# Earlier start of the feed-forward stage in the per-iteration step schedule of a raw-semaphore transformer layer kernel

A Trainium2 kernel in raw Bass, reviewed for correctness before it was run.

## The reference

~~~python
import numpy as np
import jax
import jax.numpy as jnp
def _softmax(x, axis=-1):
    return jax.nn.softmax(x, axis=axis)
def _gelu(x):
    return jax.nn.gelu(x, approximate=True)
def _silu(x):
    return jax.nn.silu(x)
def _sigmoid(x):
    return jax.nn.sigmoid(x)
def _layernorm(x, axis=-1, eps=1e-05):
    m = jnp.mean(x, axis=axis, keepdims=True)
    v = jnp.var(x, axis=axis, keepdims=True)
    return (x - m) / jnp.sqrt(v + eps)
def _scatter_add(tgt, idx, src, axis=0):
    return tgt.at[idx].add(src)
def _segment_sum(src, seg, n):
    return jax.ops.segment_sum(src, seg, n)
kernel_name = 'mk_seq_preln_d1_jaxref_r4_818c5d'
def setup_inputs(seed: int=0):
    np.random.seed(seed)
    _w = jnp.asarray
    def _L0_attn_setup():
        import jax, jax.numpy as jnp
        import numpy as np
        import math
        H = 16
        N_EMBD = 256
        EPS = 1e-05
        key = jax.random.key(seed)
        ks = jax.random.split(key, 6)
        B, T, C = (2, 512, 256)
        x = jax.random.normal(ks[0], (B, T, C), dtype=jnp.float32)
        s = 0.02
        Wq = jax.random.normal(ks[1], (C, N_EMBD), dtype=jnp.float32) * s
        Wk = jax.random.normal(ks[2], (C, N_EMBD), dtype=jnp.float32) * s
        Wv = jax.random.normal(ks[3], (C, N_EMBD), dtype=jnp.float32) * s
        Wo = jax.random.normal(ks[4], (N_EMBD, C), dtype=jnp.float32) * s
        return {'x': x, 'Wq': Wq, 'bq': jnp.zeros((N_EMBD,), jnp.float32), 'Wk': Wk, 'bk': jnp.zeros((N_EMBD,), jnp.float32), 'Wv': Wv, 'bv': jnp.zeros((N_EMBD,), jnp.float32), 'Wo': Wo, 'bo': jnp.zeros((C,), jnp.float32), 'gamma': jnp.ones((C,), jnp.float32), 'beta': jnp.zeros((C,), jnp.float32)}
    _L0_attn_in = _L0_attn_setup()
    def _L0_ffn_setup():
        import jax, jax.numpy as jnp
        import numpy as np
        import math
        D_IN = 256
        FEATURES = (1024, 1024, 256)
        BATCH, SEQ = (8, 512)
        def _conn_dense(kernel_bool, x):
            w = jnp.where(kernel_bool, jnp.float32(1.0), jnp.float32(-1.0))
            return x @ w
        key = jax.random.key(seed)
        kx, kk0, kk1, kk2 = jax.random.split(key, 4)
        x = jax.random.normal(kx, (BATCH, SEQ, D_IN), dtype=jnp.float32)
        k0 = jax.random.randint(kk0, (2 * D_IN, FEATURES[0]), 0, 2).astype(jnp.bool_)
        k1 = jax.random.randint(kk1, (FEATURES[0], FEATURES[1]), 0, 2).astype(jnp.bool_)
        k2 = jax.random.randint(kk2, (FEATURES[1], FEATURES[2]), 0, 2).astype(jnp.bool_)
        s0 = jnp.asarray(1.0 / math.sqrt(2 * D_IN), dtype=jnp.float32)
        s1 = jnp.asarray(1.0 / math.sqrt(FEATURES[0]), dtype=jnp.float32)
        s2 = jnp.asarray(1.0 / math.sqrt(FEATURES[1]), dtype=jnp.float32)
        return {'x': x, 'k0': k0, 'k1': k1, 'k2': k2, 's0': s0, 's1': s1, 's2': s2}
    _L0_ffn_in = _L0_ffn_setup()
    _d = {'L0_attn_x': _L0_attn_in['x'], 'L0_attn_Wq': _L0_attn_in['Wq'], 'L0_attn_bq': _L0_attn_in['bq'], 'L0_attn_Wk': _L0_attn_in['Wk'], 'L0_attn_bk': _L0_attn_in['bk'], 'L0_attn_Wv': _L0_attn_in['Wv'], 'L0_attn_bv': _L0_attn_in['bv'], 'L0_attn_Wo': _L0_attn_in['Wo'], 'L0_attn_bo': _L0_attn_in['bo'], 'L0_attn_gamma': _L0_attn_in['gamma'], 'L0_attn_beta': _L0_attn_in['beta'], 'L0_ffn_k0': _L0_ffn_in['k0'], 'L0_ffn_k1': _L0_ffn_in['k1'], 'L0_ffn_k2': _L0_ffn_in['k2'], 'L0_ffn_s0': _L0_ffn_in['s0'], 'L0_ffn_s1': _L0_ffn_in['s1'], 'L0_ffn_s2': _L0_ffn_in['s2']}
    _x0 = _d['L0_attn_x']
    _d['L0_attn_x'] = jax.random.normal(jax.random.fold_in(jax.random.key(seed), 1), (16, 512, 256), dtype=_x0.dtype)
    del _x0
    return _d
def reference(L0_attn_x, L0_attn_Wq, L0_attn_bq, L0_attn_Wk, L0_attn_bk, L0_attn_Wv, L0_attn_bv, L0_attn_Wo, L0_attn_bo, L0_attn_gamma, L0_attn_beta, L0_ffn_k0, L0_ffn_k1, L0_ffn_k2, L0_ffn_s0, L0_ffn_s1, L0_ffn_s2):
    def _L0_attn_ref(x, Wq, bq, Wk, bk, Wv, bv, Wo, bo, gamma, beta):
        import jax, jax.numpy as jnp
        import numpy as np
        import math
        H = 16
        N_EMBD = 256
        EPS = 1e-05
        B, T, _ = x.shape
        Dh = N_EMBD // H
        def split_heads(y):
            return y.reshape(B, T, H, Dh).transpose(0, 2, 1, 3)
        q = split_heads(x @ Wq + bq)
        k = split_heads(x @ Wk + bk)
        v = split_heads(x @ Wv + bv)
        att = jnp.einsum('bhtd,bhsd->bhts', q, k) * (1.0 / math.sqrt(Dh))
        causal = jnp.tril(jnp.ones((T, T), dtype=bool))
        att = jnp.where(causal[None, None], att, -jnp.inf)
        att = jax.nn.softmax(att, axis=-1)
        o = jnp.einsum('bhts,bhsd->bhtd', att, v)
        o = o.transpose(0, 2, 1, 3).reshape(B, T, N_EMBD)
        y = o @ Wo + bo
        mu = jnp.mean(y, axis=-1, keepdims=True)
        var = jnp.var(y, axis=-1, keepdims=True)
        return (y - mu) * jax.lax.rsqrt(var + EPS) * gamma + beta
    def _L0_ffn_ref(x, k0, k1, k2, s0, s1, s2):
        import jax, jax.numpy as jnp
        import numpy as np
        import math
        D_IN = 256
        FEATURES = (1024, 1024, 256)
        BATCH, SEQ = (8, 512)
        def _conn_dense(kernel_bool, x):
            w = jnp.where(kernel_bool, jnp.float32(1.0), jnp.float32(-1.0))
            return x @ w
        h = jnp.concatenate([x, -x], axis=-1)
        h = s0 * _conn_dense(k0, h)
        h = jax.nn.relu(h) * 2
        h = s1 * _conn_dense(k1, h)
        h = jax.nn.relu(h) * 2
        h = s2 * _conn_dense(k2, h)
        return h
    x = L0_attn_x
    x = x + _L0_attn_ref(_layernorm(x, axis=-1), L0_attn_Wq, L0_attn_bq, L0_attn_Wk, L0_attn_bk, L0_attn_Wv, L0_attn_bv, L0_attn_Wo, L0_attn_bo, L0_attn_gamma, L0_attn_beta)
    x = x + _L0_ffn_ref(_layernorm(x, axis=-1), L0_ffn_k0, L0_ffn_k1, L0_ffn_k2, L0_ffn_s0, L0_ffn_s1, L0_ffn_s2)
    return x
_drawn_inputs = setup_inputs
def setup_inputs(seed=0):
    import zlib
    import numpy as np
    out = dict(_drawn_inputs(seed))
    spreads = {'L0_attn_bq': (0.0, 0.8),
     'L0_attn_bk': (0.0, 0.8),
     'L0_attn_bv': (0.0, 0.1),
     'L0_attn_bo': (0.0, 0.1),
     'L0_attn_gamma': (1.0, 0.2),
     'L0_attn_beta': (0.0, 0.1)}
    factors = {'L0_attn_Wq': 6.756, 'L0_attn_Wk': 6.378}
    for name, (base, spread) in spreads.items():
        noise = np.random.default_rng([zlib.crc32(name.encode()), seed]).standard_normal(out[name].shape)
        drawn = base * np.exp(spread * noise) if base else spread * noise
        out[name] = jnp.asarray(drawn.astype(out[name].dtype))
    for name, factor in factors.items():
        out[name] = (out[name] * factor).astype(out[name].dtype)
    return out
~~~

## The kernel before

This version passed the check below.

~~~python
import concourse.bass as bass
from concourse import mybir
from contextlib import ExitStack
P = 128
def layer_kernel(nc, x, Wq, bq, Wk, bk, Wv, bv, Wo, bo, gamma, beta, k0, k1, k2, s0, s1, s2, out):
    f32, bf16, f16, u8 = mybir.dt.float32, mybir.dt.bfloat16, mybir.dt.float16, mybir.dt.uint8
    ALU, ACT, AX = mybir.AluOpType, mybir.ActivationFunctionType, mybir.AxisListType
    B, T, C = x.shape
    H = 16
    D = C // H
    F = k1.shape[0]
    EPS = 1e-5
    NT = T // P
    KC = C // P
    KF = F // P
    HT = H // KC
    SLOT_Q = (0, 0, 1, 1, 0, 2)
    SLOT_K = (0, 1, 0, 1, 2, 0)
    ROWS_QK = 16 * len(SLOT_Q)
    ROWS_SHIFT = ROWS_QK + 3
    QB = ((3,), (2, 0), (1,))
    NU = H * len(QB)
    NS = (H // 2) * NT
    NG = H // 4
    NC_USES = 2 + 2 * KF + 2
    H2_SCALE = 1.0 / 16.0
    LOOP0, LOOP1 = 3, 15
    xv = x.rearrange("b (n p) c -> b p n c", p=P)
    ov = out.rearrange("b (n p) c -> b p n c", p=P)
    ctx = ExitStack()
    with ctx:
        def place(h):
            return (h % HT) * KC + h // HT
        def sb(name, shape, dt):
            return ctx.enter_context(nc.sbuf_tensor(name, shape, dt))
        def sem(name):
            return ctx.enter_context(nc.semaphore(name))
        ident = sb("ident", [P, P], f32)
        identh = sb("identh", [P, P], bf16)
        causal = sb("causal", [P, T], bf16)
        wqk = sb("wqk", [P, 4, KC, P], f32)
        wv = sb("wv", [P, KC, C], f32)
        wo = sb("wo", [P, KC, C], f32)
        bqk = sb("bqk", [P, 4], f32)
        rows = sb("rows", [P, 4, C], f32)
        bv_r, bo_r, gamma_r, beta_r = (rows[:, n, :] for n in range(4))
        w0 = sb("w0", [P, KC, F], f16)
        w1 = sb("w1", [P, KF, F], f16)
        w2 = sb("w2", [P, KF, C], f16)
        sc = sb("sc", [P, 16], f32)
        neghalf = sb("neghalf", [P, NT], f32)
        x_in = sb("x_in", [P, NT, C], f32)
        resid = sb("resid", [P, T], f32)
        qS = [sb(f"qS{n}", [P, H, T], bf16) for n in range(2)]
        kS = [sb(f"kS{n}", [P, H, T], bf16) for n in range(2)]
        vv = [sb(f"vv{n}", [P, NT, H, D, 2], f32) for n in range(2)]
        rowmax = sb("rowmax", [P, NT, H], f32)
        negr = resid[:, 0:NT * H].rearrange("p (n h) -> p n h", n=NT)
        mparts = sb("mparts", [P, NT, 3 * H], bf16)
        mT = sb("mT", [2 * 3 * H, NT // 2, P], bf16)
        probs = [sb(f"probs{n}", [P, 4, T], f32) for n in range(2)]
        osum = [sb(f"osum{n}", [P, T], f32) for n in range(2)]
        asum = sb("asum", [P, 2, KC, T], f32)
        att, sums = asum[:, 0], asum[:, 1]
        y = sb("y", [P, NT, C], f32)
        x1 = [sb(f"x1_{n}", [P, NT, C], f32) for n in range(2)]
        zT = [sb(f"zT{n}", [P, KC, T], f16) for n in ("h", "l")]
        h1 = [sb(f"h1{n}", [P, KF, T], f16) for n in ("h", "l")]
        h2 = [sb(f"h2{n}", [P, KF, T], f16) for n in ("h", "l")]
        xnT = h1[0][:, 0:2 * KC, :].rearrange("p a t -> p (a t)").bitcast(f32).rearrange("p (k t) -> p k t", k=KC)
        halves = [h[:, :, :].bitcast(bf16).rearrange("p (n t) c -> p n t c", t=KC) for h in h1]
        parts = [[halves[1][:, 0], halves[1][:, 1], halves[1][:, 2]],
                 [halves[1][:, 3], halves[0][:, 2], halves[0][:, 3]]]
        k1_raw = h2[0][:, :, :].rearrange("p a t -> p (a t)").bitcast(u8)[:, 0:KF * F].rearrange("p (k f) -> p k f", k=KF)
        h2l_raw = h2[1][:, :, :].rearrange("p a t -> p (a t)").bitcast(u8)
        k0_raw = h2l_raw[:, 0:2 * KC * F].rearrange("p (k f) -> p k f", k=2 * KC)
        k2_raw = h2l_raw[:, 2 * KC * F:2 * KC * F + KF * C].rearrange("p (k c) -> p k c", k=KF)
        wq_raw = att[:, :, 0:C]
        wk_raw = sums[:, :, 0:C]
        psA = ctx.enter_context(nc.psum_tensor("psA", [P, 2, T], f32))
        psB = ctx.enter_context(nc.psum_tensor("psB", [P, 2, T], f32))
        psV = ctx.enter_context(nc.psum_tensor("psV", [P, T], f32))
        psC = ctx.enter_context(nc.psum_tensor("psC", [P, 3, T], f32))
        s_wraw = sem("wq_wk_loaded")
        s_wts = sem("weights_loaded")
        s_kraw = sem("ffn_bits_loaded")
        s_ones = sem("ones_under_k")
        s_scl = sem("scalars_loaded")
        s_zero = sem("pool_cleared")
        s_const = sem("constants_ready")
        s_wqk = sem("wqk_ready")
        s_sgn = sem("signs_ready")
        s_sgs = sem("signs_steps")
        s_w0d = sem("w0_difference")
        s_wffn = sem("ffn_weights_ready")
        s_x = sem("x_loaded")
        s_xT = sem("xT_in_psum")
        s_xnT = sem("xnT_ready")
        s_qk = sem("qk_in_psum")
        s_hi = sem("qk_high_ready")
        s_r1 = sem("qk_rest_ready")
        s_mid = sem("qk_mid_ready")
        s_lo = sem("qk_low_ready")
        s_stack = [sem(f"stacked_{w}") for w in "qk"]
        s_vps = sem("v_in_psum")
        s_v = sem("v_ready")
        s_s = sem("scores_in_psum")
        s_max = sem("max_taken")
        s_seen = sem("waits_apart")
        s_mstep = sem("max_part_steps")
        s_mparts = sem("max_parts_ready")
        s_mTps = sem("maxT_in_psum")
        s_mT = sem("maxT_ready")
        s_shift = sem("shift_rows_loaded")
        s_st = sem("scoresT_in_psum")
        s_exp = sem("exp_done")
        s_tri = sem("probs_masked")
        s_pv = sem("pv_done")
        s_o = sem("pv_copied")
        s_pack = [sem(f"packed{n}") for n in range(2)]
        s_rec = sem("sums_inverted")
        s_att = sem("attention_divided")
        s_res = sem("residual_loaded")
        s_xb = sem("residual_plus_beta")
        s_wo = sem("wo_in_psum")
        s_y = sem("y_ready")
        s_yg = sem("y_times_gamma")
        s_x1 = sem("x1_ready")
        s_c = sem("ffn_in_psum")
        s_ch = sem("ffn_high_ready")
        s_cl = sem("ffn_bank_read")
        s_out = sem("out_stored")
        class Norm:
            def __init__(self, tag):
                self.stats = sb(f"stats_{tag}", [P, NT, 6], f32)
                self.mv = sb(f"mv_{tag}", [P, NT, 2], f32)
                self.ve = sb(f"ve_{tag}", [P, NT], f32)
                self.rstd = sb(f"rstd_{tag}", [P, NT], f32)
                self.s_stats, self.s_mv, self.s_ve, self.s_rstd, self.s_out = (
                    sem(f"{tag}_{w}") for w in ("stats", "mean_var", "var_eps", "rstd", "normed"))
        ln1, lny, ln2 = Norm("ln1"), Norm("lny"), Norm("ln2")
        block = ctx.enter_context(nc.Block())
        def past(row, first=0):
            return not isinstance(row, int) or row > first
        def run(eng, iteration):
            for i in range(LOOP0):
                iteration(i, i % 2)
            with eng.Fori(LOOP0, LOOP1 - 1, 2) as i:
                iteration(i, LOOP0 % 2, True)
                iteration(i + 1, (LOOP0 + 1) % 2, True)
            for i in range(LOOP1, B + 3):
                iteration(i, i % 2)
        def stages(i, looped):
            def row(n):
                return n if looped or 0 <= n < B else None
            return row(i), row(i - 1), row(i - 2), row(i - 3), row(i + 1)
        SUB, FFN_START, S_START = 4, 5, 7
        STEPS = SUB * NS
        PIECES = KF * KC + KF * KF
        def spread(step, total, first, last):
            def upto(n):
                return min(total, max(0, -(-(n - first) * total // (last - first))))
            return range(upto(step), upto(step + 1))
        def s_units(step):
            return spread(step, NU, SUB * S_START, STEPS)
        def ffn_pieces(step):
            return spread(step, PIECES, SUB * FFN_START, STEPS - SUB)
        def ffn_done(step):
            ends = [KC * (m + 1) - 1 for m in range(KF)] + [KC * KF + KF * (m + 1) - 1 for m in range(KF)]
            return [2 + ends.index(n) for n in ffn_pieces(step) if n in ends]
        def c_bank(u):
            return psC[:, 2 if u == NC_USES - 1 else u % 3, :]
        @block.sync
        def _(sp):
            sp.dma_start(x_in[:, :, :], xv[0]).then_inc(s_x, 16)
            sp.dma_start(wq_raw, Wq.rearrange("(k p) n -> p k n", p=P)).then_inc(s_wraw, 16)
            sp.dma_start(wk_raw, Wk.rearrange("(k p) n -> p k n", p=P)).then_inc(s_wraw, 16)
            for n, s in enumerate((s0, s1, s2)):
                sp.dma_start(sc[:, n:n + 1], s.partition_broadcast(P)).then_inc(s_scl, 16)
            with nc.allow_non_contiguous_dma(reason="biases to partitions in (d, head) order"):
                for j in range(4):
                    b = (bq, bk)[j // 2]
                    src = b[(j % 2) * P:(j % 2 + 1) * P].rearrange("(h d o) -> d h o", d=D, o=1)
                    sp.dma_start(bqk[:, j:j + 1], src).then_inc(s_wts, 16)
            sp.dma_start(wv[:, :, :], Wv.rearrange("(k p) n -> p k n", p=P)).then_inc(s_wts, 16)
            for n, r in enumerate((bv, bo, gamma, beta)):
                sp.dma_start(rows[:, n, :], r.partition_broadcast(P)).then_inc(s_wts, 16)
            sp.dma_start(wo[:, :, :], Wo.rearrange("(k p) n -> p k n", p=P)).then_inc(s_wts, 16)
            sp.dma_start(k0_raw, k0.rearrange("(k p) f -> p k f", p=P)).then_inc(s_kraw, 16)
            sp.dma_start(k1_raw, k1.rearrange("(k p) f -> p k f", p=P)).then_inc(s_kraw, 16)
            sp.dma_start(k2_raw, k2.rearrange("(k p) c -> p k c", p=P)).then_inc(s_kraw, 16)
            def stack(a, par, kind):
                dst, slots = (qS, kS)[kind][par], (SLOT_Q, SLOT_K)[kind]
                for part in range(3):
                    sp.wait_ge((s_hi, s_mid, s_lo)[part], 4 * a + 2 * kind + 2)
                    for n in range(len(slots)):
                        if slots[n] == part:
                            sp.dma_start(dst[16 * n:16 * n + 16, :, :],
                                         parts[kind][part]).then_inc(s_stack[kind], 16)
            def pack(b, g):
                sp.wait_ge(s_o, NG * b + g + 1)
                r = (g % 2) * 64
                sp.dma_start(asum[r:r + 64, :, g // 2, :], osum[g % 2][:, :]).then_inc(s_pack[g % 2], 16)
            def store(c, par, n):
                sp.wait_ge(s_cl, NC_USES * c + NC_USES - 1 + n)
                sp.dma_start(ov[c][:, 2 * n:2 * n + 2, :], x1[par][:, 2 * n:2 * n + 2, :]).then_inc(s_out, 16)
            def iteration(i, par, looped=False):
                a, b, c, cr, an = stages(i, looped)
                if a is not None:
                    stack(a, par, 0)
                if b is not None:
                    sp.wait_ge(s_mT, b + 1)
                    dst = qS[1 - par][ROWS_QK:ROWS_SHIFT, :, :].rearrange("r h (n e q) -> r e h n q", e=2, q=P)
                    for e in range(2):
                        sp.dma_start(dst[:, e], mT[3 * H * e:3 * H * (e + 1), :, :]).then_inc(s_shift, 16)
                if a is not None:
                    stack(a, par, 1)
                if cr is not None:
                    store(cr, 1 - par, 1)
                if b is not None:
                    if past(b, 1):
                        sp.wait_ge(s_out, 32 * (b - 1))
                    sp.dma_start(x1[1 - par][:, :, :], xv[b]).then_inc(s_res, 16)
                if an is not None:
                    sp.wait_ge(s_xT, 2 * an)
                    sp.dma_start(x_in[:, :, :], xv[an]).then_inc(s_x, 16)
                if b is not None:
                    for g in range(NG):
                        pack(b, g)
                if c is not None:
                    store(c, par, 0)
            run(sp, iteration)
            sp.wait_ge(s_out, 32 * B)
        @block.gpsimd
        def _(pool):
            pool.memset(ident[:, :], 0.0)
            pool.memset(identh[:, :], 0.0)
            pool.memset(causal[:, :], 0.0)
            pool.memset(neghalf[:, :], -0.5).then_inc(s_zero, 1)
            pool.wait_ge(s_zero, 1)
            for m in (ident, identh):
                pool.affine_select(out=m[:, :], in_=m[:, :], compare_op=ALU.not_equal, fill=1.0, base=0,
                                   pattern=[[-1, P]], channel_multiplier=1)
            diag = causal[:, T - P:T]
            pool.affine_select(out=diag, in_=diag, compare_op=ALU.is_ge, fill=-3.0e38, base=0,
                               pattern=[[-1, P]], channel_multiplier=1).then_inc(s_const, 1)
            def rstd(ln, row):
                pool.wait_ge(ln.s_ve, row + 1)
                pool.tensor_tensor(ln.rstd[:, :], ln.ve[:, :], neghalf[:, :], ALU.pow).then_inc(ln.s_rstd, 1)
            rstd(ln1, 0)
            pool.wait_ge(ln1.s_rstd, 1)
            for n in range(2):
                pool.memset(kS[n][ROWS_QK:ROWS_SHIFT, :, :], 1.0).then_inc(s_ones, 1)
                pool.wait_ge(s_ones, n + 1)
            pool.wait_ge(s_kraw, 16 * 3)
            pool.wait_ge(s_sgn, 1)
            for k in range(KF):
                pool.tensor_scalar(w1[:, k, :], k1_raw[:, k, :], sc[:, 5:6], sc[:, 6:7], ALU.mult, ALU.add)
            pool.tensor_scalar(w2[:, :, :], k2_raw, 2.0, -1.0, ALU.mult, ALU.add).then_inc(s_wffn, 1)
            def triangle(b, s):
                j, pr = s // 2, s % 2
                pool.wait_ge(s_exp, NS * b + s + 1)
                pool.sem_inc(s_seen, 1)
                p = probs[j % 2][:, 2 * pr:2 * pr + 2, 0:P]
                pool.affine_select(out=p, in_=p, compare_op=ALU.is_ge, fill=0.0, base=0,
                                   pattern=[[0, 2], [1, P]], channel_multiplier=-1).then_inc(s_tri, 1)
            def iteration(i, par, looped=False):
                a, b, c, cr, an = stages(i, looped)
                if c is not None:
                    rstd(lny, c)
                    rstd(ln2, c)
                for s in range(NS):
                    if b is not None:
                        triangle(b, s)
                    if b is not None and s == 20:
                        pool.wait_ge(s_res, 16 * (b + 1))
                        pool.tensor_tensor(x1[1 - par][:, :, :], x1[1 - par][:, :, :],
                                           beta_r[:, None, :].to_broadcast([P, NT, C]), ALU.add).then_inc(s_xb, 1)
                    if s == 16 and an is not None:
                        rstd(ln1, an)
            run(pool, iteration)
        @block.scalar
        def _(act):
            act.wait_ge(s_wts, 16 * 10)
            def qk_high(a, j):
                act.wait_ge(s_qk, 4 * a + j + 1)
                if past(a):
                    act.wait_ge(s_stack[j // 2], 96 * a)
                act.activation(parts[j // 2][0][:, j % 2, :], psA[:, j % 2, :], ACT.Identity,
                               bias=bqk[:, j:j + 1]).then_inc(s_hi, 1)
            def ffn_high(c, u):
                act.wait_ge(s_c, NC_USES * c + u + 1)
                if u < 2:
                    act.activation(zT[0][:, u, :], c_bank(u), ACT.Copy).then_inc(s_ch, 1)
                else:
                    h = (h1 if u < 2 + KF else h2)[0]
                    act.activation(h[:, (u - 2) % KF, :], c_bank(u), ACT.Relu).then_inc(s_ch, 1)
            def exp(b, s):
                g, kb, pr = s // 8, (s % 8) // 2, s % 2
                j, n = s // 2, T - P * kb
                act.wait_ge(s_st, NS * b + s + 1)
                if past(b) or j > 1:
                    act.wait_ge(s_pv, (NS // 2) * b + j - 1)
                act.activation(probs[j % 2][:, 2 * pr:2 * pr + 2, 0:n], psB[:, :, 0:n], ACT.Exp,
                               scale=D ** -0.5).then_inc(s_exp, 1)
            def pv_copy(b, g):
                act.wait_ge(s_pv, (NS // 2) * b + 4 * g + 4)
                if past(b) or g > 1:
                    act.wait_ge(s_pack[g % 2], 16 * (2 * b + g // 2))
                act.activation(osum[g % 2][:, :], psV[:, :], ACT.Copy).then_inc(s_o, 1)
            def iteration(i, par, looped=False):
                a, b, c, cr, an = stages(i, looped)
                if a is not None:
                    for k in range(KC):
                        act.wait_ge(s_xT, 2 * a + k + 1)
                        act.activation(xnT[:, k, :], psA[:, k, :], ACT.Copy).then_inc(s_xnT, 1)
                    qk_high(a, 0)
                    qk_high(a, 1)
                if b is not None:
                    act.wait_ge(s_mTps, b + 1)
                    if past(b):
                        act.wait_ge(s_shift, 32 * b)
                    act.activation(mT[:, :, :].rearrange("r n q -> r (n q)"),
                                   psV[0:2 * 3 * H, :].bitcast(bf16)[:, 0:T // 2], ACT.Copy).then_inc(s_mT, 1)
                if a is not None:
                    qk_high(a, 2)
                    qk_high(a, 3)
                for step in range(STEPS):
                    s = step // SUB
                    if b is not None and step % SUB == 0:
                        exp(b, s)
                        if s % 8 == 2 and s > 8:
                            pv_copy(b, s // 8 - 1)
                    if c is not None:
                        if step == SUB * FFN_START - SUB:
                            ffn_high(c, 0)
                            ffn_high(c, 1)
                        for u in ffn_done(step - 1):
                            if u == 2 and a is not None:
                                act.wait_ge(s_stack[0], 96 * (a + 1))
                                act.wait_ge(s_stack[1], 96 * (a + 1))
                            ffn_high(c, u)
                if b is not None:
                    pv_copy(b, NG - 1)
            run(act, iteration)
        @block.vector
        def _(dve):
            def norm_stats(ln, row, src):
                for n in range(NT):
                    last = dve.bn_stats(ln.stats[:, n, :], src[:, n, :])
                last.then_inc(ln.s_stats, 1)
                dve.wait_ge(ln.s_stats, row + 1)
                dve.sem_inc(s_seen, 1)
                for n in range(NT):
                    last = dve.bn_aggr(ln.mv[:, n, :], ln.stats[:, n, :])
                last.then_inc(ln.s_mv, 1)
                dve.wait_ge(ln.s_mv, row + 1)
                dve.tensor_scalar(ln.ve[:, :], ln.mv[:, :, 1], EPS, None, ALU.add).then_inc(ln.s_ve, 1)
            def norm_apply(ln, row, dst, src):
                dve.wait_ge(ln.s_rstd, row + 1)
                for n in range(NT):
                    last = dve.tensor_scalar(dst[:, n, :], src[:, n, :], ln.mv[:, n, 0:1], ln.rstd[:, n:n + 1],
                                             ALU.subtract, ALU.mult)
                last.then_inc(ln.s_out, 1)
            dve.wait_ge(s_x, 16)
            dve.wait_ge(s_const, 1)
            norm_stats(ln1, 0, x_in)
            norm_apply(ln1, 0, x_in, x_in)
            dve.wait_ge(s_wraw, 16 * 2)
            for j in range(4):
                raw = (wq_raw, wk_raw)[j // 2]
                for k in range(KC):
                    last = dve.tensor_copy(
                        wqk[:, j, k, :].rearrange("p (d h) -> p d h", h=HT),
                        raw[:, k, (j % 2) * P:(j % 2 + 1) * P].rearrange("p (h d) -> p d h", d=D))
            last.then_inc(s_wqk, 1)
            for n in range(2):
                dve.memset(vv[n][:, :, :, :, 1].rearrange("p n h d -> p (n h) d"), 1.0)
            dve.wait_ge(s_scl, 16 * 3)
            steps = [0]
            def step(ins):
                steps[0] += 1
                ins.then_inc(s_sgs, 1)
                dve.wait_ge(s_sgs, steps[0])
            step(dve.tensor_scalar(sc[:, 8:10], sc[:, 0:2], 0.0, None, ALU.is_gt))
            step(dve.tensor_scalar(sc[:, 10:12], sc[:, 0:2], 0.0, None, ALU.is_lt))
            step(dve.tensor_tensor(sc[:, 12:14], sc[:, 8:10], sc[:, 10:12], ALU.subtract))
            step(dve.tensor_scalar(sc[:, 3:4], sc[:, 12:13], 2.0, None, ALU.mult))
            step(dve.tensor_scalar(sc[:, 5:6], sc[:, 13:14], 2.0 * H2_SCALE, None, ALU.mult))
            dve.tensor_scalar(sc[:, 6:7], sc[:, 13:14], -H2_SCALE, None, ALU.mult).then_inc(s_sgn, 1)
            step(dve.tensor_tensor(sc[:, 14:16], sc[:, 0:2], sc[:, 12:14], ALU.mult))
            step(dve.tensor_tensor(sc[:, 8:9], sc[:, 14:15], sc[:, 15:16], ALU.mult))
            step(dve.tensor_tensor(sc[:, 9:10], sc[:, 8:9], sc[:, 2:3], ALU.mult))
            step(dve.tensor_scalar(sc[:, 7:8], sc[:, 9:10], 4.0 / H2_SCALE, None, ALU.mult))
            dve.wait_ge(s_wts, 16 * 10)
            def w0_difference():
                dve.wait_ge(s_kraw, 16 * 3)
                for k in range(KC):
                    last = dve.tensor_tensor(w0[:, k, :], k0_raw[:, k, :], k0_raw[:, KC + k, :], ALU.subtract)
                last.then_inc(s_w0d, 1)
                dve.wait_ge(s_w0d, 1)
                dve.tensor_scalar(w0[:, :, :], w0[:, :, :], sc[:, 3:4], None, ALU.mult).then_inc(s_wffn, 1)
            def qk_parts(a, j):
                high, mid, low = (part[:, j % 2, :] for part in parts[j // 2])
                if past(a) or j > 0:
                    dve.wait_ge(s_lo, 4 * a + j)
                if j == 0 and past(a):
                    dve.wait_ge(s_mparts, a)
                dve.wait_ge(s_hi, 4 * a + j + 1)
                dve.scalar_tensor_tensor(out=resid[:, :], in0=psA[:, j % 2, :], scalar=bqk[:, j:j + 1], in1=high,
                                         op0=ALU.add, op1=ALU.subtract).then_inc(s_r1, 1)
                dve.wait_ge(s_r1, 4 * a + j + 1)
                dve.tensor_copy(mid, resid[:, :]).then_inc(s_mid, 1)
                dve.wait_ge(s_mid, 4 * a + j + 1)
                dve.tensor_tensor(low, resid[:, :], mid, ALU.subtract).then_inc(s_lo, 1)
            def v_copy(a, par, n):
                dve.wait_ge(s_vps, 2 * a + n + 1)
                for e in range(2):
                    last = dve.tensor_tensor(
                        vv[par][:, 2 * n + e, :, :, 0],
                        psA[:, n, e * C:(e + 1) * C].rearrange("p (h d) -> p h d", d=D),
                        bv_r.rearrange("p (h d) -> p h d", d=D), ALU.add)
                last.then_inc(s_v, 1)
            def unit_max(a, u):
                h, at = u // len(QB), 0
                dve.wait_ge(s_s, NU * a + u + 1)
                dve.sem_inc(s_seen, 1)
                for qb in QB[u % len(QB)]:
                    n = (qb + 1) * P
                    sc_ = psA[:, u % 2, at:at + n]
                    last = dve.tensor_tensor_reduce(out=sc_, in0=sc_, in1=causal[:, T - n:T], scale=1.0,
                                                    scalar=-3.0e38, op0=ALU.add, op1=ALU.max,
                                                    accum_out=rowmax[:, qb, h:h + 1])
                    at += n
                last.then_inc(s_max, 1)
            def max_parts(a):
                dve.wait_ge(s_max, NU * (a + 1))
                if past(a):
                    dve.wait_ge(s_mTps, a)
                part = [mparts[:, :, H * n:H * n + H] for n in range(3)]
                dve.tensor_scalar(part[0], rowmax[:, :, :], -1.0, None, ALU.mult).then_inc(s_mstep, 1)
                dve.wait_ge(s_mstep, 3 * a + 1)
                dve.scalar_tensor_tensor(out=negr[:, :, :], in0=rowmax[:, :, :], scalar=-1.0, in1=part[0],
                                         op0=ALU.mult, op1=ALU.subtract).then_inc(s_mstep, 1)
                dve.wait_ge(s_mstep, 3 * a + 2)
                dve.tensor_copy(part[1], negr[:, :, :]).then_inc(s_mstep, 1)
                dve.wait_ge(s_mstep, 3 * a + 3)
                dve.tensor_tensor(part[2], negr[:, :, :], part[1], ALU.subtract).then_inc(s_mparts, 1)
            def divide(b, t):
                dve.wait_ge(s_pack[0], 16 * (2 * b + t + 1))
                dve.wait_ge(s_pack[1], 16 * (2 * b + t + 1))
                dve.reciprocal(sums[:, t, :], sums[:, t, :]).then_inc(s_rec, 1)
                dve.wait_ge(s_rec, KC * b + t + 1)
                dve.tensor_tensor(att[:, t, :], att[:, t, :], sums[:, t, :], ALU.mult).then_inc(s_att, 1)
            def ffn_low(c, u):
                dve.wait_ge(s_ch, (NC_USES - 2) * c + u + 1)
                if u < 2:
                    dve.tensor_tensor(zT[1][:, u, :], c_bank(u), zT[0][:, u, :], ALU.subtract).then_inc(s_cl, 1)
                else:
                    h, m = (h1 if u < 2 + KF else h2), (u - 2) % KF
                    dve.scalar_tensor_tensor(out=h[1][:, m, :], in0=c_bank(u), scalar=0.0, in1=h[0][:, m, :],
                                             op0=ALU.max, op1=ALU.subtract).then_inc(s_cl, 1)
            def finish(c, par, n):
                u = NC_USES - 2 + n
                dve.wait_ge(s_c, NC_USES * c + u + 1)
                o = x1[par][:, 2 * n:2 * n + 2, :].rearrange("p n c -> p (n c)")
                dve.scalar_tensor_tensor(out=o, in0=c_bank(u), scalar=sc[:, 7:8], in1=o,
                                         op0=ALU.mult, op1=ALU.add).then_inc(s_cl, 1)
            def iteration(i, par, looped=False):
                a, b, c, cr, an = stages(i, looped)
                if a is not None:
                    qk_parts(a, 0)
                    qk_parts(a, 1)
                if c is not None:
                    for n in range(2):
                        dve.wait_ge(s_wo, 2 * c + n + 1)
                        dve.tensor_tensor(y[:, 2 * n:2 * n + 2, :],
                                          psB[:, n, :].rearrange("p (n c) -> p n c", n=2),
                                          bo_r[:, None, :].to_broadcast([P, 2, C]), ALU.add).then_inc(s_y, 1)
                    dve.wait_ge(s_y, 2 * c + 2)
                    norm_stats(lny, c, y)
                if a is not None:
                    qk_parts(a, 2)
                if c is not None:
                    dve.wait_ge(lny.s_rstd, c + 1)
                    for n in range(NT):
                        last = dve.scalar_tensor_tensor(out=y[:, n, :], in0=y[:, n, :], scalar=lny.mv[:, n, 0:1],
                                                        in1=gamma_r, op0=ALU.subtract, op1=ALU.mult)
                    last.then_inc(s_yg, 1)
                    dve.wait_ge(s_yg, c + 1)
                    dve.wait_ge(s_xb, c + 1)
                    xr = x1[par]
                    for n in range(NT):
                        last = dve.scalar_tensor_tensor(out=xr[:, n, :], in0=y[:, n, :], scalar=lny.rstd[:, n:n + 1],
                                                        in1=xr[:, n, :], op0=ALU.mult, op1=ALU.add)
                    last.then_inc(s_x1, 1)
                    dve.wait_ge(s_x1, c + 1)
                    norm_stats(ln2, c, xr)
                if a is not None:
                    qk_parts(a, 3)
                if c is not None:
                    norm_apply(ln2, c, y, x1[par])
                if a is not None:
                    for n in range(2):
                        v_copy(a, par, n)
                if cr is not None:
                    finish(cr, 1 - par, 1)
                if c is not None:
                    ffn_low(c, 0)
                    ffn_low(c, 1)
                if not looped and i == 0:
                    w0_difference()
                for step in range(STEPS):
                    s = step // SUB
                    if a is not None:
                        for u in s_units(step):
                            unit_max(a, u)
                    if c is not None:
                        for u in ffn_done(step - 2):
                            ffn_low(c, u)
                    if an is not None and step == SUB * 14:
                        dve.wait_ge(s_x, 16 * (an + 1))
                        norm_stats(ln1, an, x_in)
                    if an is not None and step == SUB * 18:
                        norm_apply(ln1, an, x_in, x_in)
                    if b is not None and step == SUB * 25:
                        divide(b, 0)
                if a is not None:
                    max_parts(a)
                if b is not None:
                    divide(b, 1)
                if c is not None:
                    finish(c, par, 0)
            run(dve, iteration)
        @block.tensor
        def _(pe):
            pe.wait_ge(s_const, 1)
            def x_transposed(a):
                pe.wait_ge(ln1.s_out, a + 1)
                if past(a):
                    pe.wait_ge(s_max, NU * a)
                for k in range(KC):
                    for n in range(NT):
                        last = pe.transpose(psA[:, k, n * P:(n + 1) * P], x_in[:, n, k * P:(k + 1) * P], ident[:, :])
                    last.then_inc(s_xT, 1)
            def qk(a, j):
                if j == 0:
                    pe.wait_ge(s_xnT, 2 * a + 2)
                if j == 0 and not past(a):
                    pe.wait_ge(s_wqk, 1)
                    pe.wait_ge(s_wts, 16 * 10)
                if j >= 2:
                    pe.wait_ge(s_r1, 4 * a + j - 1)
                for k in range(KC):
                    last = pe.matmul(psA[:, j % 2, :], wqk[:, j, k, :], xnT[:, k, :], start=(k == 0), stop=(k == KC - 1))
                last.then_inc(s_qk, 1)
            def v(a, n):
                pe.wait_ge(s_r1, 4 * a + 3 + n)
                for e in range(2):
                    t = 2 * n + e
                    for k in range(KC):
                        last = pe.matmul(psA[:, n, e * C:(e + 1) * C], xnT[:, k, t * P:(t + 1) * P], wv[:, k, :],
                                         start=(k == 0), stop=(k == KC - 1))
                last.then_inc(s_vps, 1)
            def scores(a, par, u):
                h, at = u // len(QB), 0
                if u == 0:
                    pe.wait_ge(s_stack[0], 96 * (a + 1))
                    pe.wait_ge(s_stack[1], 96 * (a + 1))
                    pe.wait_ge(s_v, 2 * a + 2)
                if u >= 2:
                    pe.wait_ge(s_max, NU * a + u - 1)
                for qb in QB[u % len(QB)]:
                    n = (qb + 1) * P
                    last = pe.matmul(psA[:, u % 2, at:at + n], qS[par][0:ROWS_QK, h, qb * P:(qb + 1) * P],
                                     kS[par][0:ROWS_QK, h, 0:n], start=True, stop=True)
                    at += n
                last.then_inc(s_s, 1)
            def max_transposed(b):
                pe.wait_ge(s_mparts, b + 1)
                if past(b):
                    pe.wait_ge(s_o, NG * b)
                o = psV[0:2 * 3 * H, :].bitcast(bf16)
                for n in range(NT // 2):
                    last = pe.transpose(o[:, n * P:(n + 1) * P],
                                        mparts[:, 2 * n:2 * n + 2, :].rearrange("q e m -> q (e m)"), identh[:, :])
                last.then_inc(s_mTps, 1)
            def scores_t(b, par, s):
                g, kb, pr = s // 8, (s % 8) // 2, s % 2
                if s == 0:
                    pe.wait_ge(s_shift, 32 * (b + 1))
                if s == 0 and not past(b):
                    pe.wait_ge(s_ones, 2)
                if past(b) or s > 0:
                    pe.wait_ge(s_exp, NS * b + s)
                if s == 0 and past(b):
                    pe.wait_ge(s_y, 2 * b)
                for e in range(2):
                    h = 4 * g + 2 * pr + e
                    last = pe.matmul(psB[:, e, 0:T - kb * P], kS[par][0:ROWS_SHIFT, place(h), kb * P:(kb + 1) * P],
                                     qS[par][0:ROWS_SHIFT, place(h), kb * P:T], start=True, stop=True)
                last.then_inc(s_st, 1)
            def pv(b, par, j):
                g, kb = j // NT, j % NT
                pe.wait_ge(s_tri, NS * b + 2 * j + 2)
                if kb == 0:
                    if g > 0:
                        pe.wait_ge(s_o, NG * b + g)
                    else:
                        pe.wait_ge(s_mT, b + 1)
                for i4 in range(4):
                    last = pe.matmul(psV[32 * i4:32 * i4 + 32, kb * P:T], vv[par][:, kb, 4 * g + i4].rearrange("p d e -> p (d e)"),
                                     probs[j % 2][:, i4, 0:T - kb * P], start=(kb == 0), stop=(kb == NT - 1))
                last.then_inc(s_pv, 1)
            def project(c):
                pe.wait_ge(s_att, KC * (c + 1))
                pe.wait_ge(s_exp, NS * (c + 1))
                for n in range(NT):
                    for t in range(KC):
                        last = pe.matmul(psB[:, n // 2, (n % 2) * C:(n % 2 + 1) * C], att[:, t, n * P:(n + 1) * P],
                                         wo[:, t, :], start=(t == 0), stop=(t == KC - 1))
                    if n % 2:
                        last.then_inc(s_wo, 1)
            def c_free(c, u):
                if u > 2:
                    pe.wait_ge(s_cl, NC_USES * c + min(u, NC_USES - 2) - 2)
                elif past(c):
                    pe.wait_ge(s_cl, NC_USES * c - (u < 2))
            def z_transposed(c):
                pe.wait_ge(ln2.s_out, c + 1)
                for u in range(KC):
                    c_free(c, u)
                    for n in range(NT):
                        last = pe.transpose(c_bank(u)[:, n * P:(n + 1) * P], y[:, n, u * P:(u + 1) * P], ident[:, :])
                    last.then_inc(s_c, 1)
            def ffn_piece(c, piece):
                first = piece < KC * KF
                m, k = divmod(piece, KC) if first else divmod(piece - KC * KF, KF)
                w, act_in, k_last, u = (w0, zT, KC - 1, 2 + m) if first else (w1, h1, KF - 1, 2 + KF + m)
                if k == 0:
                    c_free(c, u)
                if piece == 0:
                    pe.wait_ge(s_cl, NC_USES * c + 2)
                if not first and m == 0:
                    pe.wait_ge(s_cl, NC_USES * c + 2 + k + 1)
                for part in range(2):
                    last = pe.matmul(c_bank(u), w[:, k, m * P:(m + 1) * P], act_in[part][:, k, :],
                                     start=(k == 0 and part == 0), stop=(k == k_last and part == 1))
                if k == k_last:
                    last.then_inc(s_c, 1)
            def ffn3(c, n, quarter):
                u = NC_USES - 2 + n
                if quarter == 0:
                    c_free(c, u)
                    pe.wait_ge(s_cl, NC_USES * c + 2 + 2 * KF)
                e = quarter // 2
                t = 2 * n + e
                for k in range(KF // 2 * (quarter % 2), KF // 2 * (quarter % 2 + 1)):
                    for part in range(2):
                        last = pe.matmul(c_bank(u)[:, e * C:(e + 1) * C], h2[part][:, k, t * P:(t + 1) * P],
                                         w2[:, k, :], start=(k == 0 and part == 0), stop=(k == KF - 1 and part == 1))
                if quarter == 3:
                    last.then_inc(s_c, 1)
            def iteration(i, par, looped=False):
                a, b, c, cr, an = stages(i, looped)
                if a is not None:
                    x_transposed(a)
                    qk(a, 0)
                    qk(a, 1)
                if c is not None:
                    project(c)
                if b is not None:
                    max_transposed(b)
                if a is not None:
                    qk(a, 2)
                    qk(a, 3)
                for step in range(STEPS):
                    s = step // SUB
                    if b is not None and step % SUB == 0:
                        scores_t(b, 1 - par, s)
                    if a is not None and step in (SUB, 3 * SUB):
                        v(a, step // (2 * SUB))
                    if cr is not None and step % SUB == 0 and s < 4:
                        ffn3(cr, 1, s)
                    if b is not None and step % (2 * SUB) == SUB + 2 and s >= 3:
                        pv(b, 1 - par, (s - 3) // 2)
                    if c is not None and step == SUB * FFN_START - SUB + 1:
                        if not looped and c == 0:
                            pe.wait_ge(s_wffn, 2)
                        z_transposed(c)
                    if a is not None:
                        for u in s_units(step):
                            scores(a, par, u)
                    if c is not None:
                        for piece in ffn_pieces(step):
                            ffn_piece(c, piece)
                if b is not None:
                    pv(b, 1 - par, NS // 2 - 1)
                if c is not None:
                    for quarter in range(4):
                        ffn3(c, 0, quarter)
            run(pe, iteration)
_INS = ["L0_attn_x", "L0_attn_Wq", "L0_attn_bq", "L0_attn_Wk", "L0_attn_bk", "L0_attn_Wv", "L0_attn_bv",
        "L0_attn_Wo", "L0_attn_bo", "L0_attn_gamma", "L0_attn_beta", "L0_ffn_k0", "L0_ffn_k1", "L0_ffn_k2",
        "L0_ffn_s0", "L0_ffn_s1", "L0_ffn_s2"]
def kernel(**inputs):
    import numpy as np
    import concourse.bacc as bacc
    from concourse.bass_utils import run_bass_kernel_spmd
    nc = bacc.Bacc("TRN2", target_bir_lowering=False, num_devices=1)
    arrays, args = {}, []
    for name in _INS:
        a = np.ascontiguousarray(inputs[name])
        a = a.reshape(a.shape or (1,))
        arrays[f"in_{name}"] = a
        args.append(nc.dram_tensor(f"in_{name}", a.shape, mybir.dt.from_np(a.dtype), kind="ExternalInput").ap())
    shape = tuple(inputs["L0_attn_x"].shape)
    args.append(nc.dram_tensor("out_0", shape, mybir.dt.float32, kind="ExternalOutput").ap())
    layer_kernel(nc, *args)
    r = run_bass_kernel_spmd(nc, [arrays], core_ids=[0])
    return r.results[0]["out_0"]
~~~

## The change

The kernel pipelines the batch rows: while row `a` computes scores, row `b` does softmax and PV, row `c` runs its feed-forward network, and row `cr` finishes its last output half. Lowering `FFN_START` from 5 to 3 moves the transposes of the normed activations and the first feed-forward matmuls eight steps earlier. The 80 feed-forward pieces then spread over 112 steps instead of 104, so the TensorEngine carries a more even load. ScalarE and VectorE follow through the same constant and `ffn_done`.

~~~diff
--- before.py
+++ after.py
@@ -153,9 +153,9 @@
         def stages(i, looped):
             def row(n):
                 return n if looped or 0 <= n < B else None
             return row(i), row(i - 1), row(i - 2), row(i - 3), row(i + 1)
-        SUB, FFN_START, S_START = 4, 5, 7
+        SUB, FFN_START, S_START = 4, 3, 7
         STEPS = SUB * NS
         PIECES = KF * KC + KF * KF
         def spread(step, total, first, last):
             def upto(n):
~~~

## The check

The check is the build for the chip, then a run in the instruction-level simulator with its race detector on. The run must end, and the outputs must be finite and agree with the reference within bounds. The ways it can end:

A. it passes
B. a data race: two accesses to the same memory (SBUF, PSUM or DRAM) that nothing orders, a PSUM bank conflict among them
C. a semaphore race: a wait that different increments can meet, or an increment or clear that is not ordered with a wait and can change what the wait sees
D. deadlock or hang: instructions wait on each other for ever, whether the build finds the cycle, the simulator stops, or the run times out
E. NaN or inf turns up in an output or on the way
F. wrong values: finite, but they differ from the reference by more than the check allows
G. a read of memory that was never written or still holds another tile's data, or an access out of bounds
H. the build refuses the kernel: no space, an operand or instruction that the hardware rules do not allow, or a check of the builder such as low-precision accumulation
I. the chip stops the program with an error

## The review, before the run

**What moves.** With `SUB = 4`, `z_transposed(c)` on PE goes from step 17 to step 9. `ffn_high(c, 0)` and `ffn_high(c, 1)` on ACT go from step 16 to step 8, and the pieces start at step 12 instead of 20. The carry-over work does not move. `ffn3(cr, 1, s)` runs at steps 0, 4, 8 and 12, and its `s_c` increment comes in quarter 3, at step 12. The transposes of row `c` now come before the last quarter of row `cr`.

**Counts on `s_c` (least trusted).** Each row gives 20 increments, and the waits assume the order u = 0..19 within a row, then the next row. When an iteration with `cr = c-1` starts, rows up to `c-1` have given everything but u = 19, so `s_c = 20c-1`.
- Old order: quarter 3 gives 20c, then the transposes give 20c+1 and 20c+2.
- New order: transpose u=0 gives 20c, u=1 gives 20c+1, and quarter 3 gives 20c+2.

VectorE's `finish(cr, 1 - par, 1)` waits `dve.wait_ge(s_c, NC_USES * c + u + 1)` with u = 19 and its own row `cr`, which is 20·cr+20 = 20c. The first transpose of the next row now meets that wait. At i = 3 (c = 1, cr = 0), 19 increments exist and `z_transposed(1)` u=0 supplies the 20th.

**Does anything else order `finish` after quarter 3?** The preceding VectorE work is `norm_apply(ln2, c, ...)` and two `v_copy` calls. `v_copy(a, par, 1)` waits for `v(a, 1)`, which PE issues at step 12 just before `ffn3(cr, 1, 3)`. That order stops short of quarter 3.

Quarter 3 is eight matmuls of 256 columns into `psC[:, 2, 256:512]`. `finish` reads all of `psC[:, 2, :]` after only two 256-element adds, so the two are close in time and nothing orders them. For i ≥ 16, `a` is None and even the `v_copy` wait is gone. At i = 17 `finish` can run right after transpose u=0, before quarter 3, and take a half-finished sum.

This is a PE write against a VectorE read in one PSUM bank. The Trainium skill's PSUM page says such a pair must be guarded per bank and quadrant.

**Other waits on `s_c`.** `ffn_high(c, 0)` waits for 20c+1, which now means both transposes, so it is safe. `ffn_high(c, 1)` waits for 20c+2, which now means quarter 3, so it is late but safe. From u = 2 on, the counts agree again. All increments come from PE in program order, so no wait has an ambiguous increment.

**Banks.**
- Transposes use banks 0 and 1. `c_free` waits for 20c-1 on `s_cl`, which covers u=18 in bank 0 and u=16 in bank 1. Safe.
- Their `start` does not touch the open group in bank 2.
- Piece 0 (u=2, bank 2) waits `s_cl >= 20c` and then `20c+2`. It also follows quarter 3 on PE. Safe.

**Deadlock.**
- `z_transposed` at step 9 needs `ln2.s_out`, which depends on no PE work past that point.
- ACT blocks in `ffn_high(c, 1)` until PE step 12. `scores_t(b, 3)` needs `s_exp >= 32b+3`, and `exp(b, 2)` is issued at step 8 ahead of the block. No cycle.
- Pieces run at 0.714 per step. A first-layer bank is reused about seven steps after its filling, against VectorE's lag of two steps. Fine.
- `s_wffn` for c = 0 is raised by setup and by iteration 0.

**Aliased buffers.**
- `xnT` lies in `h1[0]`. Its last read is `v(a, 1)`, before piece 0 in PE order, and `ffn_high(c, 2)` waits for a later `s_c`. Safe.
- `parts` are protected by the two `s_stack` waits at u == 2.
- `h2` of row `cr` is last read in quarter 3, long before u = 10 overwrites it.
- `zT` is rewritten only after the prior row's pieces.

**Shapes, dtypes, space, numerics.** Unchanged.

Chances: A 4%, B 83%, C 4%, D 2%, E 1%, F 4%, G 1%, H 0.5%, I 0.5%.

Forecast: B

## The result

The version failed with a data race.

~~~text
PsumBankConflict: PSUM bank conflict (core 0): DVE READ(psC) and the earlier PE WRITE(psC) both use PSUM bank 7, partitions 0-31, and nothing orders them: the earlier instruction is PE instruction #814 and engine DVE is only synchronized with PE instructions through #806. Two engines may not access one 2048-byte PSUM bank within the same 32-partition quadrant at the same time, reads included and whether or not their bytes overlap (here partitions 0-127 on PE and 0-127 on DVE): the bank is one single-ported RAM per partition and the hardware does not arbitrate. On trn2 the NEFF runs to completion and NRT reports TRAINIUM_NC_ERROR_TYPE_PSUM_COLLISION (NRT_EXEC_COMPLETED_WITH_ERR, code 1004), a colliding read can return corrupted data and a colliding Activation or DVE write is mostly dropped; measured for every pairing of a PE write, an Activation read or write and a DVE read or write in one block, clean across quadrants and across banks. Order the two with a semaphore wait, or put them on different banks. (neuron-cc's scheduler fences such pairs, in a pass concourse does not run; Tile serializes the accesses to each PSUM bank.)
Prior Instruction I-6035 :  PE Matmult out=[dt.float32@psC_set+1280:[[1536, 128], [1, 256]]] in=[dt.float16@w2_set+1792:[[2048, 128], [1, 256]], dt.float16@h2l_set+3968:[[4096, 128], [1, 128]]] start_tensor_calc=False stop_tensor_calc=True tile_size=(128, 128) tile_position=(0, 0)  update:S[ffn_in_psum]++1
Current Instruction I-3455 : DVE TensorScalarPtr wait:S[ffn_in_psum]>=R[DVE_tmp_3452] out=[dt.float32@x1_0_set+512:[[1024, 128], [1, 512]]] in=[dt.float32@psC_set+1024:[[1536, 128], [1, 512]], dt.float32@sc_set+7:[[16, 128], [1, 1]], dt.float32@x1_0_set+512:[[1024, 128], [1, 512]]] op0=AluOpType.mult reverse0=False op1=AluOpType.add reverse1=False apply_transpose=False is_tensor_scalar_addr=False is_scalar_tensor_tensor=True is_tensor_tensor_scan=False negate_second_output=False  update:S[ffn_bank_read]++1
~~~

## The repair

A later version passed the same check. Against the failing version:

~~~diff
--- before.py
+++ after.py
@@ -154,7 +154,7 @@
             def row(n):
                 return n if looped or 0 <= n < B else None
             return row(i), row(i - 1), row(i - 2), row(i - 3), row(i + 1)
-        SUB, FFN_START, S_START = 4, 3, 7
+        SUB, FFN_START, S_START = 4, 4, 6
         STEPS = SUB * NS
         PIECES = KF * KC + KF * KF
         def spread(step, total, first, last):
~~~

## Why

The fault is a counting semaphore whose increments changed order. `s_c` is raised on PE 20 times per row (`NC_USES` is 20), and its waiters assume the order u = 0 to 19, row after row. The increment for u = 19 comes one iteration late, from quarter 3 of `ffn3(cr, 1, s)`, at step 12 (`step % SUB == 0 and s < 4`). The next row's transposes sit at `step == SUB * FFN_START - SUB + 1`. That was step 17 with `FFN_START` at 5 and is step 9 with 3, so two increments of row `c` now come before the last one of row `cr`.

VectorE's `finish(cr, 1 - par, 1)` waits `dve.wait_ge(s_c, NC_USES * c + u + 1)`, with its own row as `c`. For row 0 that is 20. At the end of i = 2, `s_c` is 2 + 16 + 1 = 19. In i = 3, transpose u = 0 of row 1 makes it 20, and the wait is met without quarter 3.

The tool's numbers match a count of PE transposes and matmuls:
- Iterations 0, 1 and 2 hold 88, 218 and 426, together 732.
- In i = 3, the part before the steps adds 26, giving 758.
- Step 0 ends at 768, step 4 at 782, step 8 at 792, and the transposes of step 9 at 800.
- At step 12, `scores_t` gives 802 and `v(a, 1)` gives 806. Quarter 3 is 807 to 814.

So #806 is the last matmul of `v(a, 1)`, which VectorE has seen through `v_copy(a, par, 1)`. #814 is the last matmul of quarter 3. Its printed operands agree: `psC_set+1280` is bank index 2 with e = 1, `w2_set+1792` is k = 7, and it carries the `ffn_in_psum` update. The reader takes `psC_set+1024` with 512 columns and updates `x1_0_set+512`, which is `finish` with n = 1 on `x1[0]`. Its register wait value places it in the `Fori` body, and i = 3 is that loop's first trip.

In the repair, `FFN_START` at 4 removes the fault. The transposes move to step 13, after quarter 3 at step 12, so PE program order again gives 20c from quarter 3, then 20c+1 and 20c+2. `finish` then waits for the matmul that completes its bank. This is a real ordering, so it cures the race and does not merely silence the check. The margin is one step: `FFN_START` must be at least 4 while the last quarter stays at step 12.

`S_START` going from 7 to 6 has nothing to do with the race. It starts the score units at step 24 instead of 28 and spreads them over 104 steps instead of 100; the order of the `s_c` increments and the accesses to `psC` stay the same. The repair was run with both constants together. `FFN_START = 4` with `S_START = 7` is not among the runs shown, though the arithmetic above is the same for it.

The run stopped at the conflict, so it shows no output values and does not reach the last iterations. There `a` is None and the accidental ordering through `v_copy` is gone.

## On a chip

It can fail there: the Trainium skill's PSUM page and the tool message say that a PE write and a VectorE read in one bank and quadrant at the same time are not arbitrated, that the run ends with status 1004, and that the colliding read can return wrong data. By the code, the read can also come before quarter 3 has added k = 4 to 7, so the stored half row could hold an incomplete sum even without a collision in the same cycle. No chip run is shown.

## The review in hindsight

The review was right, in cause and in letter. The deciding step was to write out the values of `s_c` in the old and the new order ("transpose u=0 gives 20c, u=1 gives 20c+1, and quarter 3 gives 20c+2") and set them against the wait of `finish`.

It then asked whether some other wait hides the fault. It found the one through `v_copy(a, par, 1)` and wrote "That order stops short of quarter 3". The tool reports that same gap: VectorE is synchronized through #806, the last matmul of `v(a, 1)`, and the conflict is with #814.

It also kept the other `s_c` waiters apart, showing that `ffn_high(c, 0)` is safe and `ffn_high(c, 1)` is late but safe. No real flaw shows in the part that decided the forecast.

## What to carry to other kernels

When a schedule constant moves work on an engine, list every increment of each counting semaphore in the new program order and check that each wait value still names the same event. A total that comes out right per row does not help if increments of two rows have changed places. A wait that happens to order most of the work, as `v_copy` did here, should be followed to the exact instruction it covers. For PSUM, the ordering must cover every other engine's access to the same bank and quadrant, not just to the bytes that are read, as the Trainium skill's PSUM page requires.
